# A change to a kernel

A Trainium2 kernel in Tile for eight cores. Each change is traced through the code before it is run; then its result is given, and at the end why.

## The inputs

From the reference program:

~~~python
kernel_name = 'mk_sandwich_d2_jaxref_r8_ad774d'
~~~

The reference program's inputs, by name, type and shape, before any split over the cores:

~~~text
L0_attn_hidden_states: bfloat16 [8, 256, 256]
L0_attn_w_qkv: bfloat16 [256, 768]
L0_attn_b_qkv: bfloat16 [768]
L0_attn_w_proj: bfloat16 [256, 256]
L0_attn_b_proj: bfloat16 [256]
L0_ffn_router_w: bfloat16 [256, 64]
L0_ffn_router_bias: bfloat16 [64]
L0_ffn_wg: bfloat16 [64, 256, 64]
L0_ffn_wu: bfloat16 [64, 256, 64]
L0_ffn_wd: bfloat16 [64, 64, 256]
L0_ffn_swg: bfloat16 [2, 256, 256]
L0_ffn_swu: bfloat16 [2, 256, 256]
L0_ffn_swd: bfloat16 [2, 256, 256]
L1_attn_W_in: bfloat16 [9248, 256]
L1_attn_conv_w: bfloat16 [512, 1, 4]
L1_attn_conv_b: bfloat16 [512]
L1_attn_A_log: bfloat16 [32]
L1_attn_D_param: bfloat16 [512]
L1_attn_dt_bias: bfloat16 [32]
L1_attn_W_out: bfloat16 [256, 512]
L1_ffn_W0: bfloat16 [1024, 256]
L1_ffn_bias0: bfloat16 [1024]
L1_ffn_W1: bfloat16 [256, 1024]
L1_ffn_bias1: bfloat16 [256]
~~~

## The kernel

This version passes the check below.

~~~python
import math
import numpy as np
import ml_dtypes
from concourse import mybir
import concourse.bass as bass
BF = mybir.dt.bfloat16
F32 = mybir.dt.float32
ACTF = mybir.ActivationFunctionType
ALU = mybir.AluOpType
AX = mybir.AxisListType
def input_shard_spec():
    return {"L0_attn_hidden_states": (("core_a", "core_b", "hbm"), None, None)}
def _consts():
    bf = ml_dtypes.bfloat16
    ident = np.eye(128, dtype=np.float32)
    q = np.arange(128)
    mask = np.where(q[None, :] <= q[:, None], 0.0, -1.0e30).astype(np.float32)
    rows = np.zeros((2, 1280), np.float32)
    rows[0, 0:256] = 1.0
    rows[1, 0:256] = np.arange(256)
    slopes = np.float32([2.0 ** (-0.5 * (i + 1)) for i in range(16)])
    for h in range(16):
        r = slopes[h]
        for s in range(3):
            v = np.float32(np.asarray(r, bf))
            rows[0, 256 + 32 * h + 17 + s] = v
            r = np.float32(r - v)
            rows[1, 768 + 32 * h + 17 + s] = 1.0
        rows[0, 768 + 32 * h + 16] = 1.0
    eh = np.zeros((128, 32), np.float32)
    for s in range(3):
        for h in range(32):
            eh[(0, 64, 96)[s] + h, h] = 1.0
    big = np.concatenate([ident, mask, eh], axis=1).astype(bf)
    rows = rows.astype(bf)
    tri = (q[:, None] <= q[None, :]).astype(np.float32)
    tri2 = (q[:, None] > q[None, :]).astype(np.float32)
    return big, rows, np.concatenate([tri, tri2], axis=1).astype(np.float32)
def kernel(tc, ins, outs):
    nc = tc.nc
    out = outs[0]
    PE, V, A, G = nc.tensor, nc.vector, nc.scalar, nc.gpsimd
    cb_np, row_np, tri_np = _consts()
    row_d = nc.inline_tensor(row_np, name="kconst_row")
    cb_d = nc.inline_tensor(cb_np, name="kconst_bf")
    tri_d = nc.inline_tensor(tri_np, name="kconst_f32")
    def bcast(ap1d, n):
        return bass.AP(tensor=ap1d.tensor, offset=ap1d.offset, ap=[[0, 128], [1, n]])
    from contextlib import ExitStack
    with ExitStack() as es:
        wp = es.enter_context(tc.tile_pool(name="wp", bufs=1))
        sp = es.enter_context(tc.tile_pool(name="sp", bufs=2))
        sm = es.enter_context(tc.tile_pool(name="sm", bufs=2))
        rot = es.enter_context(tc.tile_pool(name="rot", bufs=4))
        pw = es.enter_context(tc.tile_pool(name="pw", bufs=4, space=bass.MemoryType.PSUM))
        pp = es.enter_context(tc.tile_pool(name="pp", bufs=1, space=bass.MemoryType.PSUM))
        pa = es.enter_context(tc.tile_pool(name="pa", bufs=2, space=bass.MemoryType.PSUM))
        def wk(dt=F32):
            return pw.tile([128, 512 if dt == F32 else 1024], dt, name="wk", tag="wk")
        def pk(t, dt=F32):
            return pp.tile([128, 512 if dt == F32 else 1024], dt, name=f"pk{t}", tag=f"pk{t}")
        def acc():
            return pa.tile([128, 512], F32, name="acc", tag="acc")
        def warm(ps, n):
            for _ in range(n):
                PE.matmul(ps[:], ident, zer[:, 0:1].broadcast_to([128, 512]), start=True, stop=True, skip_group_check=True)
        x_in = ins["L0_attn_hidden_states"]
        cst = wp.tile([128, 288], BF, name="cst")
        rowc = wp.tile([128, 1280], BF, name="rowc")
        bA = wp.tile([128, 1024], BF, name="bA")
        wqkv = wp.tile([128, 2, 768], BF, name="wqkv")
        va = wp.tile([128, 2, 16, 17], BF, name="va")
        mhalf = wp.tile([128, 1], F32, name="mhalf")
        bB = wp.tile([128, 1824], BF, name="bB")
        zer = wp.tile([128, 272], BF, name="zer")
        wqp = wp.tile([128, 2, 16, 32], BF, name="wqp", tag="at_wqp")
        wkp = wp.tile([128, 2, 16, 32], BF, name="wkp", tag="at_wkp")
        npads = [wp.tile([128, 512], BF, name=f"npad{t}") for t in range(2)]
        xball = wp.tile([128, 2, 256], BF, name="xball")
        xb = [xball[:, t, :] for t in range(2)]
        nc.sync.dma_start(out=xball[:], in_=x_in[0].rearrange("(t p) n -> p t n", t=2))
        nc.sync.dma_start(out=wqkv[:], in_=ins["L0_attn_w_qkv"].rearrange("(k p) n -> p k n", k=2))
        G.memset(mhalf[:], -0.5)
        G.memset(rowc[:], 0.0)
        V.memset(wkp[:], 0.0)
        V.memset(bA[:], 0.0)
        V.memset(wqp[:], 0.0)
        A.dma_start(out=cst[:], in_=cb_d[:, :])
        nc.sync.dma_start(out=rowc[0:2, :], in_=row_d[:, :])
        nc.sync.dma_start(out=bA[0:1, 0:768], in_=ins["L0_attn_b_qkv"].rearrange("(o n) -> o n", o=1))
        nc.sync.dma_start(out=bA[0:1, 768:1024], in_=ins["L0_attn_b_proj"].rearrange("(o n) -> o n", o=1))
        A.preload_act_table_set("exp_and_others")
        V.memset(zer[:], 0.0)
        G.memset(bB[:], 0.0)
        ident, mask, eh = cst[:, 0:128], cst[:, 128:256], cst[:, 256:288]
        posrow, browq, browk = rowc[:, 0:256], rowc[:, 256:768], rowc[:, 768:1280]
        onesrow = rowc[:, 0:128]
        wproj = wp.tile([128, 2, 256], BF, name="wproj")
        nc.sync.dma_start(out=wproj[:], in_=ins["L0_attn_w_proj"].rearrange("(k p) n -> p k n", k=2))
        rw = wp.tile([128, 2, 64], BF, name="rw")
        nc.sync.dma_start(out=rw[:], in_=ins["L0_ffn_router_w"].rearrange("(p k) n -> p k n", k=2))
        rbias = wp.tile([128, 64], BF, name="rbias")
        nc.sync.dma_start(out=rbias[:], in_=bcast(ins["L0_ffn_router_bias"][:], 64))
        alog = wp.tile([128, 32], BF, name="alog")
        nc.sync.dma_start(out=alog[:], in_=bcast(ins["L1_attn_A_log"][:], 32))
        Win = ins["L1_attn_W_in"]
        cw = wp.tile([128, 512, 4], BF, name="cw")
        wvT = wp.tile([128, 2, 512], BF, name="wvT")
        nc.sync.dma_start(out=cw[:].rearrange("p a b -> p (a b)"), in_=bcast(ins["L1_attn_conv_w"][:, :, :].flatten(), 2048))
        nc.sync.dma_start_transpose(out=wvT[:], in_=Win[0:512, :])
        swg = wp.tile([128, 2, 2, 256], BF, name="swg")
        nc.sync.dma_start(out=swg[:], in_=ins["L0_ffn_swg"].rearrange("s (p k) f -> p s k f", k=2))
        swu = wp.tile([128, 2, 2, 256], BF, name="swu")
        nc.sync.dma_start(out=swu[:], in_=ins["L0_ffn_swu"].rearrange("s (p k) f -> p s k f", k=2))
        swd = wp.tile([128, 4, 256], BF, name="swd")
        nc.sync.dma_start(out=swd[:], in_=ins["L0_ffn_swd"].rearrange("s (m p) d -> p (s m) d", p=128))
        NCH = 8
        NTANH = 3
        wg, wu, wd = [], [], []
        for c in range(NCH):
            a = wp.tile([128, 8, 2, 64], BF, name=f"wg{c}")
            nc.sync.dma_start(out=a[:], in_=ins["L0_ffn_wg"][8 * c:8 * c + 8].rearrange("e (p k) f -> p e k f", k=2))
            b = wp.tile([128, 8, 2, 64], BF, name=f"wu{c}")
            nc.sync.dma_start(out=b[:], in_=ins["L0_ffn_wu"][8 * c:8 * c + 8].rearrange("e (p k) f -> p e k f", k=2))
            d = wp.tile([128, 4, 256], BF, name=f"wd{c}")
            nc.sync.dma_start(out=d[:], in_=ins["L0_ffn_wd"][8 * c:8 * c + 8].rearrange("(m e) f d -> (e f) m d", e=2))
            wg.append(a)
            wu.append(b)
            wd.append(d)
        tri = wp.tile([128, 256], F32, name="tri")
        nc.sync.dma_start(out=tri[:], in_=tri_d[:, :])
        Dbc = wp.tile([128, 512], BF, name="Dbc")
        nc.sync.dma_start(out=Dbc[:], in_=bcast(ins["L1_attn_D_param"][:], 512))
        for nm, o, n in (("L1_attn_conv_b", 0, 512), ("L1_attn_dt_bias", 512, 32), ("L1_ffn_bias0", 544, 1024), ("L1_ffn_bias1", 1568, 256)):
            nc.sync.dma_start(out=bB[0:1, o:o + n], in_=ins[nm].rearrange("(o n) -> o n", o=1))
        wgtT = wp.tile([128, 2, 512], BF, name="wgtT")
        nc.sync.dma_start_transpose(out=wgtT[:], in_=Win[512:1024, :])
        wdtT = wp.tile([128, 2, 32], BF, name="wdtT")
        nc.sync.dma_start_transpose(out=wdtT[:], in_=Win[9216:9248, :])
        wBT, wCT = [], []
        for c in range(4):
            a = wp.tile([128, 2, 1024], BF, name=f"wBT{c}", tag=f"wBTt{c}")
            nc.sync.dma_start_transpose(out=a[:], in_=Win[1024 + 1024 * c:2048 + 1024 * c, :])
            b = wp.tile([128, 2, 1024], BF, name=f"wCT{c}")
            nc.sync.dma_start_transpose(out=b[:], in_=Win[5120 + 1024 * c:6144 + 1024 * c, :])
            wBT.append(a)
            wCT.append(b)
        woT = wp.tile([128, 4, 256], BF, name="woT")
        nc.sync.dma_start_transpose(out=woT[:], in_=ins["L1_attn_W_out"][:, :])
        w0T = []
        w1T = []
        for k in range(2):
            a = wp.tile([128, 1, 1024], BF, name=f"w0T{k}")
            nc.sync.dma_start_transpose(out=a[:], in_=ins["L1_ffn_W0"][:, 128 * k:128 * k + 128])
            w0T.append(a[:, 0, :])
            a = wp.tile([128, 4, 256], BF, name=f"w1T{k}")
            nc.sync.dma_start_transpose(out=a[:], in_=ins["L1_ffn_W1"][:, 512 * k:512 * k + 512])
            w1T.append(a)
        qT = wp.tile([128, 4, 256], BF, name="qT", tag="at_qT")
        kT = wp.tile([128, 4, 256], BF, name="kT", tag="at_kT")
        def rstd(mv):
            rs = sm.tile([128, 1], F32, name="rs", tag="rs", bufs=4)
            ve = sm.tile([128, 1], F32, name="ve", tag="ve", bufs=4)
            V.tensor_scalar(ve[:], mv[:, 1:2], 1e-5, None, op0=ALU.add)
            G.tensor_tensor(rs[:], ve[:], mhalf[:], op=ALU.pow)
            return rs
        def stats(src):
            st = sm.tile([128, 6], F32, name="st", tag="st", bufs=4)
            V.bn_stats(out=st[:], in_=src)
            mv = sm.tile([128, 2], F32, name="mv", tag="mv", bufs=4)
            V.bn_aggr(out=mv[:], in_=st[:])
            return mv, rstd(mv)
        def norm(src, dst):
            mv, rs = stats(src)
            V.tensor_scalar(dst, src, mv[:, 0:1], rs[:], op0=ALU.subtract, op1=ALU.mult)
        def post(y, xold, name):
            mv, rs = stats(y)
            tmp = sp.tile([128, 256], F32, name="lnt", tag="lnt")
            V.tensor_scalar(tmp[:], y, mv[:, 0:1], None, op0=ALU.subtract)
            xn = sp.tile([128, 256], F32, name=name, tag="x2" if name == "x2" else "x13")
            V.scalar_tensor_tensor(xn[:], tmp[:], rs[:], xold, op0=ALU.mult, op1=ALU.add)
            return xn
        def transT(t, src_aps, dst, eng, ps=None):
            ps = pk(t, BF) if ps is None else ps
            n = len(src_aps)
            for i, s in enumerate(src_aps):
                PE.transpose(ps[:, 128 * i:128 * i + 128], s, ident)
            o = ps[:, 0:128 * n].rearrange("p (k n) -> p k n", k=n)
            if eng is A:
                A.copy(dst, o)
            else:
                V.tensor_copy(dst, o)
        def v4(ps):
            return ps[:].rearrange("p (a b) -> p a b", a=4)
        wj = wp.tile([128, 4, 2, 512], BF, name="wj")
        aexp = wp.tile([128, 32], F32, name="aexp")
        def attn(t):
            T = slice(128 * t, 128 * t + 128)
            def banks(diag, lhs, rhs):
                bks = [wk() for _ in range(4)]
                if diag:
                    for i in range(4):
                        PE.matmul(v4(bks[i]), lhs, rhs.rearrange("p (o n) -> p o n", o=1).broadcast_to([128, 4, 128]), start=True, stop=True)
                return bks
            if t == 0:
                b1 = banks(True, ident, mask)
            xn = sp.tile([128, 256], BF, name="xn1", tag="xn", bufs=3)
            mv, rs = stats(xb[t])
            yield
            V.tensor_scalar(xn[:], xb[t], mv[:, 0:1], rs[:], op0=ALU.subtract, op1=ALU.mult)
            xT = sp.tile([128, 2, 128], BF, name="x1T", tag="xT", bufs=4)
            transT(t, [xn[:, 0:128], xn[:, 128:256]], xT[:], V)
            yield
            def vproj():
                ps = pk(1 - t)
                for k in range(2):
                    PE.matmul(ps[:, 0:256], xT[:, k, :], wqkv[:, k, 512:768], start=(k == 0), stop=False)
                PE.matmul(ps[:, 0:256], onesrow, bA[:, 512:768], start=False, stop=True)
                A.copy(va[:, t, :, 0:16], ps[:, 0:256].rearrange("p (h d) -> p h d", h=16))
            for (w, br, dst) in ((wkp, browk, kT), (wqp, browq, qT)):
                ps = pk(0 if w is wkp else 1)
                for m in range(4):
                    o = ps[:, 128 * m:128 * m + 128]
                    for k in range(2):
                        PE.matmul(o, w[:, k, 4 * m:4 * m + 4, :], xT[:, k, :], start=(k == 0), stop=False)
                    PE.matmul(o, br[:, 128 * m:128 * m + 128], posrow[:, T], start=False, stop=True)
                A.copy(dst[:, :, T], v4(ps))
                if t == 1 and w is wqp:
                    vproj()
                yield
            mx = []
            blocks = [(kt, i) for kt in range(t + 1) for i in range(4)]
            bks = {}
            def score(n):
                kt, i = blocks[n]
                K = slice(128 * kt, 128 * kt + 128)
                if t == 0:
                    bk = b1[i]
                else:
                    bk = pk(i % 2)
                    if kt == t:
                        warm(bk, 1 if i in (0, 1) else 0)
                        PE.matmul(v4(bk), ident, mask.rearrange("p (o n) -> p o n", o=1).broadcast_to([128, 4, 128]), start=True, stop=True)
                for m in range(4):
                    R = slice(32 * i, 32 * i + 32)
                    PE.matmul(bk[:, 128 * m:128 * m + 128], qT[R, m, T], kT[R, m, K], start=(kt != t), stop=True, skip_group_check=True)
                bks[n] = bk
            def reduce(n):
                kt, i = blocks[n]
                if i == 0:
                    mx.append(sm.tile([128, 4, 4], F32, name="nm", tag="nm"))
                V.tensor_reduce(mx[kt][:, :, i], v4(bks.pop(n)), axis=AX.X, op=ALU.max, negate=True)
            if t == 0:
                for n in range(4):
                    score(n)
                    reduce(n)
                yield
                vproj()
                yield
            else:
                score(0)
                yield
                for n in range(8):
                    if n < 7:
                        score(n + 1)
                    reduce(n)
                    yield
            if t == 0:
                b2 = banks(True, mask, ident)
            npad = npads[t]
            dst = npad[:].rearrange("p (a b) -> p a b", a=16)[:, :, 16]
            if t == 0:
                V.tensor_copy(dst, mx[0][:].rearrange("p a b -> p (a b)"))
            else:
                V.tensor_tensor(dst, mx[0][:].rearrange("p a b -> p (a b)"), mx[1][:].rearrange("p a b -> p (a b)"), op=ALU.min)
            yield
            if t == 1:
                b2 = banks(True, mask, ident)
            ps = pa.tile([128, 1024], BF, name="npT", tag="acc") if t == 0 else pk(1, BF)
            for m in range(4):
                PE.transpose(ps[:, 128 * m:128 * m + 128], npad[:, 128 * m:128 * m + 128], ident)
            q2 = sp.tile([128, 4, 128], BF, name="q2", tag="w1k", bufs=4)
            V.tensor_tensor(q2[:], qT[:, :, T], ps[:, 0:512].rearrange("p (a b) -> p a b", a=4), op=ALU.add)
            yield
            av = acc()
            PE.matmul(av[:, 0:272], ident, zer[:], start=True, stop=True, skip_group_check=True)
            blocks2 = [(kt, i) for kt in range(t, -1, -1) for i in range(4)]
            n = len(blocks2)
            ps_ = {}
            for idx in range(n + 4):
                if idx < n:
                    kt, i = blocks2[idx]
                    K = slice(128 * kt, 128 * kt + 128)
                    bk = b2[i] if kt == t else wk()
                    for m in range(4):
                        R = slice(32 * i, 32 * i + 32)
                        PE.matmul(bk[:, 128 * m:128 * m + 128], kT[R, m, K], q2[R, m, :], start=(kt != t), stop=True, skip_group_check=True)
                    p = rot.tile([128, 4, 128], BF, name="P", tag="P", bufs=5)
                    A.activation(p[:], v4(bk), ACTF.Exp)
                    ps_[idx] = p
                if idx >= 4:
                    kt, i = blocks2[idx - 4]
                    p = ps_.pop(idx - 4)
                    for m in range(4):
                        h = 4 * m + i
                        PE.matmul(av[:, 17 * h:17 * h + 17], p[:, m, :], va[:, kt, h, :], start=False, stop=True, skip_group_check=True)
                if t == 1 and idx == 3:
                    warm(pk(1), 4)
                if t == 1 and idx == 5:
                    warm(pk(1), 2)
                if idx in ((0, 1, 2, 3, 5) if t == 0 else (3, 5, 7)):
                    yield
            yield
            av3 = av[:, 0:272].rearrange("p (h d) -> p h d", h=16)
            ri = sm.tile([128, 16], F32, name="ri", tag="ri")
            V.reciprocal(ri[:], av3[:, :, 16])
            at = sp.tile([128, 256], BF, name="at", tag="at")
            V.tensor_tensor(at[:].rearrange("p (h d) -> p h d", h=16), av3[:, :, 0:16], ri[:].rearrange("p (h o) -> p h o", o=1).broadcast_to([128, 16, 16]), op=ALU.mult)
            yield
            if t == 1:
                warm(pk(1), 2)
            aT = sp.tile([128, 2, 128], BF, name="aT", tag="xT", bufs=4)
            transT(t, [at[:, 0:128], at[:, 128:256]], aT[:], V, wk(BF) if t == 0 else pk(1, BF))
            yield
            y = pk(t)
            for k in range(2):
                PE.matmul(y[:, 0:256], aT[:, k, :], wproj[:, k, :], start=(k == 0), stop=False)
            PE.matmul(y[:, 0:256], onesrow, bA[:, 768:1024], start=False, stop=True)
            mv, rs = stats(y[:, 0:256])
            tmp = sp.tile([128, 256], F32, name="lnt", tag="lnt")
            V.tensor_scalar(tmp[:], y[:, 0:256], mv[:, 0:1], None, op0=ALU.subtract)
            yield
            xn = sp.tile([128, 256], F32, name="x1", tag="x13")
            V.scalar_tensor_tensor(xn[:], tmp[:], rs[:], xb[t], op0=ALU.mult, op1=ALU.add)
            X1[t] = xn
            yield
        def moe(t):
            x1 = X1[t]
            xn = sp.tile([128, 256], BF, name="xn2", tag="xn", bufs=3)
            mv, rs = stats(x1[:])
            if t == 1:
                yield
            V.tensor_scalar(xn[:], x1[:], mv[:, 0:1], rs[:], op0=ALU.subtract, op1=ALU.mult)
            xn_k = xn[:].rearrange("p (n k) -> p k n", k=2)
            xT = sp.tile([128, 2, 128], BF, name="x2T", tag="xT", bufs=4)
            transT(t, [xn_k[:, 0, :], xn_k[:, 1, :]], xT[:], V)
            yield
            lg = pk(t)
            for k in range(2):
                PE.matmul(lg[:, 0:64], xT[:, k, :], rw[:, k, :], start=(k == 0), stop=(k == 1))
            sel = sm.tile([128, 64], F32, name="sel", tag="sel")
            V.tensor_tensor(sel[:], lg[:, 0:64], rbias[:], op=ALU.add)
            m8 = sm.tile([128, 8], F32, name="m8", tag="m8")
            V.max(m8[:], sel[:])
            nmx = sm.tile([128, 1], F32, name="nmx", tag="nmx")
            V.tensor_reduce(nmx[:], lg[:, 0:64], axis=AX.X, op=ALU.max, negate=True)
            ee = sm.tile([128, 64], F32, name="ee", tag="ee")
            A.activation(ee[:], lg[:, 0:64], ACTF.Exp, bias=nmx[:])
            em = sm.tile([128, 64], F32, name="em", tag="em")
            ssum = sm.tile([128, 1], F32, name="ssum", tag="ssum")
            V.scalar_tensor_tensor(em[:], sel[:], m8[:, 3:4], ee[:], op0=ALU.is_ge, op1=ALU.mult, accum_out=ssum[:])
            rsum = sm.tile([128, 1], F32, name="rsum", tag="rsum")
            V.reciprocal(rsum[:], ssum[:])
            cmb = sm.tile([128, 64], F32, name="cmb", tag="cmb")
            V.tensor_scalar(cmb[:], em[:], rsum[:], None, op0=ALU.mult)
            yield
            y = acc()
            order = [NCH] + list(range(NCH))
            hs = {}
            for ci in range(NCH + 2):
                if ci <= NCH:
                    c = order[ci]
                    g, u = wk(), wk()
                    for (ps, w, sw) in ((g, wg, swg), (u, wu, swu)):
                        for k in range(2):
                            rhs = w[c][:, :, k, :] if c < NCH else sw[:, :, k, :]
                            PE.matmul(ps[:], xT[:, k, :], rhs, start=(k == 0), stop=(k == 1))
                    sg = rot.tile([128, 512], BF, name="sg", tag="ra0")
                    gu = rot.tile([128, 512], BF, name="gu", tag="rb")
                    if t == 0 and ci < NTANH:
                        th = rot.tile([128, 512], F32, name="th", tag="th", bufs=1)
                        A.activation(th[:], g[:], ACTF.Tanh, scale=0.5)
                        yield
                        V.scalar_tensor_tensor(sg[:], th[:], 1.0, g[:], op0=ALU.add, op1=ALU.mult)
                        V.scalar_tensor_tensor(gu[:], sg[:], 0.5, u[:], op0=ALU.mult, op1=ALU.mult)
                    else:
                        A.activation(sg[:], g[:], ACTF.Silu)
                        V.tensor_tensor(gu[:], sg[:], u[:], op=ALU.mult)
                    if c < NCH:
                        h = rot.tile([128, 512], BF, name="h", tag="rc")
                        G.tensor_tensor(h[:].rearrange("p (e f) -> p e f", e=8), gu[:].rearrange("p (e f) -> p e f", e=8), cmb[:, 8 * c:8 * c + 8].rearrange("p (e o) -> p e o", o=1).broadcast_to([128, 8, 64]), op=ALU.mult)
                    else:
                        h = gu
                    hs[ci] = h
                if ci > 0:
                    c = order[ci - 1]
                    h = hs.pop(ci - 1)
                    hT = rot.tile([128, 4, 128], BF, name="hT", tag="P", bufs=5)
                    transT(t, [h[:, 128 * j:128 * j + 128] for j in range(4)], hT[:], A if ci % 2 or (t == 0 and ci <= NTANH) else V, wk(BF) if t == 0 and ci < NTANH else None)
                    for j in range(4):
                        rhs = wd[c][:, j, :] if c < NCH else swd[:, j, :]
                        PE.matmul(y[:, 0:256], hT[:, j, :], rhs, start=(ci == 1 and j == 0), stop=(ci == NCH + 1 and j == 3))
                yield
            X2[t] = post(y[:, 0:256], x1[:], "x2")
            yield
        x3T = wp.tile([128, 2, 259], BF, name="x3T")
        BT0 = [wp.tile([128, 8, 128], BF, name=f"BT0_{i}", tag=f"at_{n}") for i, n in enumerate(("wqp", "wkp", "qT", "kT"))]
        mst = {}
        c3s = [wp.tile([128, 128], BF, name=f"c3_{t}") for t in range(2)]
        def mamba(t):
            x2 = X2[t]
            xn = sp.tile([128, 256], BF, name="xn3", tag="xn", bufs=3)
            norm(x2[:], xn[:])
            o0 = 3 + 128 * t
            transT(t, [xn[:, 0:128], xn[:, 128:256]], x3T[:, :, o0:o0 + 128], V)
            xt = [x3T[:, k, o0:o0 + 128] for k in range(2)]
            yield
            dps = pk(t)
            for k in range(2):
                PE.matmul(dps[:, 0:32], xt[k], wdtT[:, k, :], start=(k == 0), stop=False)
            PE.matmul(dps[:, 0:32], onesrow, bB[:, 512:544], start=False, stop=True)
            z = sm.tile([128, 32], F32, name="z", tag="z")
            V.tensor_copy(z[:], dps[:, 0:32])
            vps = pk(t)
            for j in range(4):
                for k in range(2):
                    PE.matmul(vps[:], x3T[:, k, 128 * t + j:128 * t + j + 128], wj[:, j, k, :], start=(j == 0 and k == 0), stop=False)
            PE.matmul(vps[:], onesrow, bB[:, 0:512], start=False, stop=True)
            yield
            gps = wk()
            for k in range(2):
                PE.matmul(gps[:], xt[k], wgtT[:, k, :], start=(k == 0), stop=(k == 1))
            val = sp.tile([128, 512], BF, name="val", tag="val")
            gate = sp.tile([128, 512], BF, name="gate", tag="gate")
            for (ps, dst) in ((vps, val), (gps, gate)):
                if t == 0:
                    A.activation(dst[:], ps[:], ACTF.Silu)
                else:
                    xm = rot.tile([128, 512], F32, name="xm", tag="th", bufs=1)
                    V.tensor_scalar(xm[:], ps[:], -80.0, None, op0=ALU.max)
                    A.activation(xm[:], xm[:], ACTF.Exp, scale=-1.0)
                    A.activation(xm[:], xm[:], ACTF.Ln, bias=1.0)
                    A.activation(xm[:], xm[:], ACTF.Exp, scale=-1.0)
                    V.tensor_tensor(dst[:], ps[:], xm[:], op=ALU.mult)
            ab = sm.tile([128, 32], F32, name="ab", tag="ab")
            A.activation(ab[:], z[:], ACTF.Abs)
            yield
            stt = {}
            def proj(g):
                c, o = g // 2, 512 * (g % 2)
                bp, cp = wk(), wk()
                for (ps, w) in ((bp, wBT), (cp, wCT)):
                    for j in range(4):
                        for k in range(2):
                            PE.matmul(ps[:, 128 * j:128 * j + 128], w[c][:, k, o + 128 * j:o + 128 * j + 128], xt[k], start=(k == 0), stop=(k == 1))
                if t == 0:
                    BT = BT0[g // 2][:, 4 * (g % 2):4 * (g % 2) + 4, :]
                else:
                    BT = rot.tile([128, 4, 128], BF, name="BT", tag="BT", bufs=3)[:]
                A.copy(BT, v4(bp))
                CT = rot.tile([128, 4, 128], BF, name="CT", tag=f"ra{t}", bufs=4 - t)
                A.copy(CT[:], v4(cp))
                stt[g] = (BT, CT)
            if t == 0:
                A.preload_act_table_set("natural_log_exp_and_others")
            e1 = sm.tile([128, 32], F32, name="e1", tag="e1")
            A.activation(e1[:], ab[:], ACTF.Exp, scale=-1.0)
            proj(0)
            l1 = sm.tile([128, 32], F32, name="l1", tag="l1")
            A.activation(l1[:], e1[:], ACTF.Ln, bias=1.0)
            dt = sm.tile([128, 32], F32, name="dt", tag="dt")
            V.scalar_tensor_tensor(dt[:], z[:], 0.0, l1[:], op0=ALU.max, op1=ALU.add)
            ld = sm.tile([128, 4, 32], F32, name="ld", tag="ld")
            V.scalar_tensor_tensor(ld[:], dt[:].rearrange("p (o h) -> p o h", o=1).broadcast_to([128, 4, 32]), -1.0, aexp[:].rearrange("p (o h) -> p o h", o=1).broadcast_to([128, 4, 32]), op0=ALU.mult, op1=ALU.mult)
            cps = pk(t)
            PE.matmul(cps[:, 128:256], ld[:].rearrange("p a h -> p (a h)"), tri[:, 0:128], start=True, stop=True)
            PE.matmul(cps[:, 0:32], tri[:, 0:128], ld[:, 0, :], start=True, stop=True)
            PE.matmul(cps[:, 32:64], tri[:, 128:256], ld[:, 0, :], start=True, stop=True)
            c3 = c3s[t]
            V.tensor_copy(c3[:], cps[:, 128:256])
            r1 = sm.tile([128, 128], F32, name="r1", tag="r1", bufs=1)
            V.tensor_tensor(r1[64:128, :], cps[64:128, 128:256], c3[64:128, :], op=ALU.subtract)
            cum = sm.tile([128, 64], F32, name="cum", tag="cum")
            V.tensor_copy(cum[:], cps[:, 0:64])
            V.tensor_copy(c3[64:128, :], r1[64:128, :])
            V.tensor_tensor(c3[96:128, :], r1[96:128, :], c3[96:128, :], op=ALU.subtract)
            yield
            cms = {}
            def cmask(g):
                cm = rot.tile([128, 4, 128], F32, name="cm", tag="cm", bufs=2)
                G.affine_select(cm[:], cum[:, 4 * g:4 * g + 4].rearrange("p (h o) -> p h o", o=1).broadcast_to([128, 4, 128]), [[0, 4], [1, 128]], ALU.is_ge, 1.0e30, base=0, channel_multiplier=-1)
                cms[g] = cm
            if t == 0:
                cmask(0)
            proj(1)
            dv = sp.tile([128, 512], BF, name="dv", tag="w1k", bufs=4)
            G.tensor_tensor(dv[:], val[:], Dbc[:], op=ALU.mult)
            if t == 0:
                cmask(1)
                es0 = sm.tile([128, 32], F32, name="es0", tag="es0")
                A.activation(es0[:], cum[:, 32:64], ACTF.Exp)
                vs = wp.tile([128, 512], BF, name="vs")
                V.tensor_tensor(vs[:].rearrange("p (h d) -> p h d", h=32), val[:].rearrange("p (h d) -> p h d", h=32), es0[:].rearrange("p (h o) -> p h o", o=1).broadcast_to([128, 32, 16]), op=ALU.mult)
                mst["vs"] = vs
            else:
                ec = sm.tile([128, 32], F32, name="ec", tag="ec")
                A.activation(ec[:], cum[:, 0:32], ACTF.Exp)
                ge = sp.tile([128, 512], BF, name="ge", tag="ge", bufs=1)
                G.tensor_tensor(ge[:].rearrange("p (h d) -> p h d", h=32), gate[:].rearrange("p (h d) -> p h d", h=32), ec[:].rearrange("p (h o) -> p h o", o=1).broadcast_to([128, 32, 16]), op=ALU.mult)
            yield
            if t == 1:
                cmask(0)
                cmask(1)
            Y = acc()
            PE.matmul(Y[:], ident, dv[:], start=True, stop=True, skip_group_check=True)
            if t == 1:
                Yo = acc()
                PE.matmul(Yo[:], ident, zer[:, 0:1].broadcast_to([128, 512]), start=True, stop=True, skip_group_check=True)
            Ls = {}
            yTs = []
            parts = ((0, 256), (256, 128), (384, 128))
            ygs = {}
            def part(q):
                c0, w = parts[q]
                C = slice(c0, c0 + w)
                yg = sp.tile([128, 256], BF, name="yg", tag="yg")
                if t == 0:
                    V.tensor_tensor(yg[:, 0:w], Y[:, C], gate[:, C], op=ALU.mult)
                else:
                    y1 = sp.tile([128, 256], F32, name="y1", tag="y1", bufs=1)
                    V.tensor_tensor(y1[:, 0:w], Yo[:, C], ge[:, C], op=ALU.mult)
                    y2 = sp.tile([128, 256], F32, name="y2", tag="y2", bufs=1)
                    V.tensor_tensor(y2[:, 0:w], Y[:, C], gate[:, C], op=ALU.mult)
                    V.tensor_tensor(yg[:, 0:w], y1[:, 0:w], y2[:, 0:w], op=ALU.add)
                ygs[q] = yg
            def partT(q):
                n = parts[q][1] // 128
                yg = ygs.pop(q)
                yT = sp.tile([128, 2, 128], BF, name="yT", tag="yT", bufs=4)
                transT(t, [yg[:, 128 * i:128 * i + 128] for i in range(n)], yT[:, 0:n, :], V, wk(BF))
                yTs.extend(yT[:, i, :] for i in range(n))
            for gi in range(9):
                if gi < 8:
                    g = gi
                    db = pk(t)
                    for j in range(4):
                        h = 4 * g + j
                        PE.matmul(db[:, 128 * j:128 * j + 128], eh[:, h:h + 1].broadcast_to([128, 128]), c3[:], start=True, stop=True)
                    df = rot.tile([128, 4, 128], F32, name="df", tag="df", bufs=2)
                    V.tensor_tensor(df[:], v4(db), cms.pop(g)[:], op=ALU.subtract)
                    if g + 2 < 8:
                        cmask(g + 2)
                    L = rot.tile([128, 4, 128], BF, name="L", tag="rb")
                    A.activation(L[:], df[:], ACTF.Exp)
                    Ls[g] = L
                if gi > 0:
                    g = gi - 1
                    BT, CT = stt.pop(g)
                    L = Ls.pop(g)
                    cbp = wk()
                    for j in range(4):
                        PE.matmul(cbp[:, 128 * j:128 * j + 128], BT[:, j, :], CT[:, j, :], start=True, stop=True)
                    M = rot.tile([128, 4, 128], BF, name="M", tag="P", bufs=5)
                    V.tensor_tensor(M[:], v4(cbp), L[:], op=ALU.mult)
                    if t == 1:
                        cop = wk()
                        for j in range(4):
                            PE.matmul(cop[:, 128 * j:128 * j + 128], BT0[g // 2][:, 4 * (g % 2) + j, :], CT[:, j, :], start=True, stop=True)
                        Mo = rot.tile([128, 4, 128], BF, name="Mo", tag="rc")
                        if g % 2 == 1:
                            A.copy(Mo[:], v4(cop))
                        else:
                            V.tensor_copy(Mo[:], v4(cop))
                    for j in range(4):
                        h = 4 * g + j
                        PE.matmul(Y[:, 16 * h:16 * h + 16], M[:, j, :], val[:, 16 * h:16 * h + 16], start=False, stop=True, skip_group_check=True)
                    if t == 1:
                        for j in range(4):
                            h = 4 * g + j
                            PE.matmul(Yo[:, 16 * h:16 * h + 16], Mo[:, j, :], mst["vs"][:, 16 * h:16 * h + 16], start=False, stop=True, skip_group_check=True)
                if gi + 2 < 8:
                    proj(gi + 2)
                if gi >= 7:
                    partT(gi - 7)
                if gi in (6, 7):
                    part(gi - 6)
                yield
            part(2)
            partT(2)
            yo = pk(t)
            for i in range(4):
                PE.matmul(yo[:, 0:256], yTs[i], woT[:, i, :], start=(i == 0), stop=(i == 3))
            X3[t] = post(yo[:, 0:256], x2[:], "x3")
            yield
        every = [wp.tile([128, 8, 256], BF, name=f"every{t}", tag=f"wBTt{t}") for t in range(2)]
        mine = wp.tile([128, 2, 256], BF, name="mine")
        def ffn(t):
            x3 = X3[t]
            xn = sp.tile([128, 256], BF, name="xn4", tag="xn", bufs=3)
            norm(x3[:], xn[:])
            xT = sp.tile([128, 2, 128], BF, name="x4T", tag="xT", bufs=4)
            transT(t, [xn[:, 0:128], xn[:, 128:256]], xT[:], V)
            hT = []
            yield
            for g in range(2):
                ps = wk()
                for j in range(4):
                    n = 4 * g + j
                    o = ps[:, 128 * j:128 * j + 128]
                    for k in range(2):
                        PE.matmul(o, w0T[k][:, 128 * n:128 * n + 128], xT[:, k, :], start=(k == 0), stop=False)
                    PE.matmul(o, bB[:, 544 + 128 * n:544 + 128 * n + 128], onesrow, start=False, stop=True)
                hh = rot.tile([128, 4, 128], BF, name="hT", tag="P", bufs=5)
                A.activation(hh[:], v4(ps), ACTF.Gelu)
                hT.append(hh)
                yield
            y = pk(t)
            for n in range(8):
                PE.matmul(y[:, 0:256], hT[n // 4][:, n % 4, :], w1T[n // 4][:, n % 4, :], start=(n == 0), stop=False)
            PE.matmul(y[:, 0:256], onesrow, bB[:, 1568:1824], start=False, stop=True)
            if t == 0:
                warm(wk(), 6)
            yield
            mv, rs = stats(y[:, 0:256])
            tmp = sp.tile([128, 256], F32, name="lnt", tag="lnt")
            V.tensor_scalar(tmp[:], y[:, 0:256], mv[:, 0:1], None, op0=ALU.subtract)
            V.scalar_tensor_tensor(mine[:, t, :], tmp[:], rs[:], x3[:], op0=ALU.mult, op1=ALU.add)
            yield
        X1, X2, X3 = {}, {}, {}
        def run(g, n=1000):
            for _ in range(n):
                if next(g, "end") == "end":
                    return
        gens = {"a": [attn(0), attn(1)], "m": [moe(0), moe(1)], "s": [mamba(0), mamba(1)], "f": [ffn(0), ffn(1)]}
        def go(spec):
            for w in spec.split():
                run(gens[w[0]]["AB".index(w[1])], int(w[2:] or 1))
        ET = mybir.EngineType
        with tc.manual_schedule(engines={ET.Activation, ET.Pool, ET.DVE}):
            go("aA1 aB1 aA1")
            for k in range(2):
                V.tensor_copy(wkp[:, k, :, 0:16], wqkv[:, k, 256:512].rearrange("p (h d) -> p h d", h=16))
                A.mul(wqp[:, k, :, 0:16], wqkv[:, k, 0:256].rearrange("p (h d) -> p h d", h=16), 1.0 / 16.0)
            V.tensor_copy(browk[0:1].rearrange("p (h c) -> p h c", h=16)[:, :, 0:16], bA[0:1, 256:512].rearrange("p (h d) -> p h d", h=16))
            A.mul(browq[0:1].rearrange("p (h c) -> p h c", h=16)[:, :, 0:16], bA[0:1, 0:256].rearrange("p (h d) -> p h d", h=16), 1.0 / 16.0)
            G.memset(va[:], 1.0)
            for t in range(2):
                G.memset(npads[t][:], 0.0)
            G.memset(x3T[:, :, 0:3], 0.0)
            A.activation(aexp[:], alog[:], ACTF.Exp)
            go("aB1 aA2 aB1")
            for j in range(4):
                for k in range(2):
                    G.tensor_tensor(wj[:, j, k, :], wvT[:, k, :], cw[:, :, j], op=ALU.mult)
        with tc.manual_schedule(engines={ET.Activation, ET.Pool, ET.DVE, ET.PE}):
            go("aA1 aB1 aA1 aB1 aA1 aB1 aA1 aB1 aA2 aB1 aA2 aB1 aA1 aB1 aA1 aA1 aB1 aA1 aB1 aB1 aB1 aA1 aB1 aA1 aB1 mA1 aB1")
            go("mA1 aB1 mA1 aB3 mA1 aB1 mA1 aB1 mB1 mA1 mA1 mB1 mB1 mA1 mB1")
        with tc.manual_schedule(engines={ET.Activation}):
            go("mA1 mB1 mA1 mB1 mA1 mB1 mA1 mB1 mA1 mB1 mA1 mB1 mA2 sA1 mB9 sA3")
        go("sA1 sB1 sA1 sB1 sA2 sB1 sA1 sB1 sA1 sB1 sA4 sB1 sA1 sB2 fA1 sB4")
        with tc.manual_schedule(engines={ET.Activation}):
            go("sB1")
        with tc.manual_schedule(engines={ET.Activation, ET.DVE, ET.PE}):
            go("sB1 fA1 sB1 fA2 fB1 fA9 fB9")
        with tc.collective(replica_groups=[list(range(8))], shared_outs=[every[0][:], every[1][:]], sems=2) as cc:
            s0, s1 = cc.sems
            for t, s in ((0, s0), (1, s1)):
                cc.remote_dma_broadcast_einops(every[t][:], mine[:, t], remote_sem=s, repeat="R p f -> S p R f")
            for t, s in ((0, s0), (1, s1)):
                cc.wait_inc(s, 16, acquire=[every[t][:]])
        for t in range(2):
            nc.sync.dma_start(out=out[:, 128 * t:128 * t + 128, :].rearrange("r p f -> p r f"), in_=every[t][:])
~~~

## The check

Each version is built for the chip and then run in the instruction-level simulator with its race detector on. The run must end, and the outputs must be finite and agree with the reference within bounds. A version can fail by a data race, a semaphore race, a deadlock, NaN or inf, wrong values, a read of memory that it has not written, or a refusal by the build. The simulator fills memory that was never written with NaN and refuses most reads of bytes that still belong to an earlier tile. Tile gives a tile its slot at its first write; tiles of one tag take their slots in the order in which the code first writes them, while other ready work may be reordered; a deadlock over slots is found when the kernel is built.

## Change 1, to the kernel above

~~~diff
--- before.py
+++ after.py
@@ -487,7 +487,7 @@
             yield
             cms = {}
             def cmask(g):
-                cm = rot.tile([128, 4, 128], F32, name="cm", tag="cm", bufs=2)
+                cm = rot.tile([128, 4, 128], F32, name="cm", tag=f"cm{t}", bufs=1)
                 G.affine_select(cm[:], cum[:, 4 * g:4 * g + 4].rearrange("p (h o) -> p h o", o=1).broadcast_to([128, 4, 128]), [[0, 4], [1, 128]], ALU.is_ge, 1.0e30, base=0, channel_multiplier=-1)
                 cms[g] = cm
             if t == 0:
@@ -496,7 +496,6 @@
             dv = sp.tile([128, 512], BF, name="dv", tag="w1k", bufs=4)
             G.tensor_tensor(dv[:], val[:], Dbc[:], op=ALU.mult)
             if t == 0:
-                cmask(1)
                 es0 = sm.tile([128, 32], F32, name="es0", tag="es0")
                 A.activation(es0[:], cum[:, 32:64], ACTF.Exp)
                 vs = wp.tile([128, 512], BF, name="vs")
@@ -510,12 +509,9 @@
             yield
             if t == 1:
                 cmask(0)
-                cmask(1)
             Y = acc()
             PE.matmul(Y[:], ident, dv[:], start=True, stop=True, skip_group_check=True)
-            if t == 1:
-                Yo = acc()
-                PE.matmul(Yo[:], ident, zer[:, 0:1].broadcast_to([128, 512]), start=True, stop=True, skip_group_check=True)
+            Mos = []
             Ls = {}
             yTs = []
             parts = ((0, 256), (256, 128), (384, 128))
@@ -548,8 +544,8 @@
                         PE.matmul(db[:, 128 * j:128 * j + 128], eh[:, h:h + 1].broadcast_to([128, 128]), c3[:], start=True, stop=True)
                     df = rot.tile([128, 4, 128], F32, name="df", tag="df", bufs=2)
                     V.tensor_tensor(df[:], v4(db), cms.pop(g)[:], op=ALU.subtract)
-                    if g + 2 < 8:
-                        cmask(g + 2)
+                    if g + 1 < 8:
+                        cmask(g + 1)
                     L = rot.tile([128, 4, 128], BF, name="L", tag="rb")
                     A.activation(L[:], df[:], ACTF.Exp)
                     Ls[g] = L
@@ -567,14 +563,19 @@
                         for j in range(4):
                             PE.matmul(cop[:, 128 * j:128 * j + 128], BT0[g // 2][:, 4 * (g % 2) + j, :], CT[:, j, :], start=True, stop=True)
                         Mo = rot.tile([128, 4, 128], BF, name="Mo", tag="rc")
-                        if g % 2 == 1:
+                        Mos.append((g, Mo))
+                        if g % 2 == 1 or g == 6:
                             A.copy(Mo[:], v4(cop))
                         else:
                             V.tensor_copy(Mo[:], v4(cop))
                     for j in range(4):
                         h = 4 * g + j
                         PE.matmul(Y[:, 16 * h:16 * h + 16], M[:, j, :], val[:, 16 * h:16 * h + 16], start=False, stop=True, skip_group_check=True)
-                    if t == 1:
+                    if t == 1 and gi == 3:
+                        Yo = acc()
+                        PE.matmul(Yo[:], ident, zer[:, 0:1].broadcast_to([128, 512]), start=True, stop=True, skip_group_check=True)
+                    while t == 1 and gi >= 3 and Mos:
+                        g, Mo = Mos.pop(0)
                         for j in range(4):
                             h = 4 * g + j
                             PE.matmul(Yo[:, 16 * h:16 * h + 16], Mo[:, j, :], mst["vs"][:, 16 * h:16 * h + 16], start=False, stop=True, skip_group_check=True)
@@ -657,7 +658,7 @@
             go("mA1 aB1 mA1 aB3 mA1 aB1 mA1 aB1 mB1 mA1 mA1 mB1 mB1 mA1 mB1")
         with tc.manual_schedule(engines={ET.Activation}):
             go("mA1 mB1 mA1 mB1 mA1 mB1 mA1 mB1 mA1 mB1 mA1 mB1 mA2 sA1 mB9 sA3")
-        go("sA1 sB1 sA1 sB1 sA2 sB1 sA1 sB1 sA1 sB1 sA4 sB1 sA1 sB2 fA1 sB4")
+        go("sA1 sB1 sA1 sB1 sA2 sB1 sA1 sB1 sA1 sB1 sA1 sB1 sA1 sB1 sA1 sB1 sA2 sB1 fA1 sB3")
         with tc.manual_schedule(engines={ET.Activation}):
             go("sB1")
         with tc.manual_schedule(engines={ET.Activation, ET.DVE, ET.PE}):
~~~

### Trace

1. Hunks in order.
 - `cm`: tag "cm" with bufs=2 becomes `cm{t}` with bufs=1.
 - `cmask(1)` is dropped from the t=0 branch and from the t=1 preamble.
 - `Yo` and its zeroing matmul leave the preamble; a list `Mos` appears.
 - Prefetch distance in the loop drops from `g + 2` to `g + 1`.
 - `Mo` copies are queued in `Mos`; the g=6 copy moves to ScalarE; `Yo` (tag "acc", pool `pa`, 2 banks) is first written at gi=3 and a `while` drains `Mos`.
 - The schedule string for sA, sB and fA is re-interleaved.

2. Space. `cm` is [128,4,128] F32, which is 2048 bytes per partition. Two slots of one tag become one slot in each of two tags: 4096 bytes both before and after. Nothing grows.

3. Segments of `mamba`. The yields come after: 1 transpose, 2 vps, 3 ab, 4 c3, 5 dv, then segment 6+gi for gi=0..8, and segment 15 for `part(2)` and x3. Before the changed string, sA has run 1 (`sA1`) plus 3 (`sA3`), so 4 segments.
 New string: sA5, sB1, sA6, sB2, sA7-8, sB3, sA9, sB4, sA10, sB5, sA11, sB6, sA12, sB7, sA13, sB8, sA14-15, sB9, fA1, sB10-12. Then come sB13, sB14, fA, sB15. Both generators get all 15 segments. fA1 reads `X3[0]`, set in sA15, which precedes it.

4. Is every mask written before it is popped? For t=0, segment 5 runs `cmask(0)`. In segment 6, gi=0 pops key 0, then `if g + 1 < 8: cmask(g + 1)` makes key 1. At gi=3, key 3 is popped and key 4 made. At gi=7, key 7 is popped and none is made. For t=1, `cmask(0)` runs at the head of segment 6, ahead of the loop. Every key exists once.

5. Can the single slot block itself? `cmask(g+1)` needs the slot that `V.tensor_tensor(df[:], v4(db), cms.pop(g)[:], ...)` still reads. That read stands earlier in the code and depends on `db` and `df`, not on the new mask. Pool then waits for the DVE read, and the next DVE read waits for Pool. The chain alternates forward without a cycle. With a tag per t, one half's masks never queue behind the other's. `cum` is in `sm` with 2 bufs, so both halves' `cum` stay live.

6. Does `Yo` get a slot? The "acc" users in code order are: y of moe(0), y of moe(1), Y of mamba(0) at sA6, Y of mamba(1) at sB6, Yo at sB9. Both moe generators reach `post` before the string, so the first two are releasable. At sB6, Y(0) and Y(1) fill the two slots. Y(0) is last read by `part(2)` in sA15, which now precedes sB9. At sB9 a slot therefore frees without depending on any later code. Previously the request stood at sB6, ahead of that read, so the new placement is easier.

7. Does the deferred accumulation see the right data? At gi=1, `Mos` gets (0, Mo0); at gi=2, (1, Mo1); at gi=3, (2, Mo2). Then `gi == 3` writes all 512 columns of `Yo` with a start=True zero product, and the loop drains g=0, 1, 2. The matmuls use h=0..3, 4..7, 8..11, with start=False after the bits have been set, so they add. At gi=4 the list holds only (3, Mo3); at gi=8 only (7, Mo7). All 32 heads are added exactly once.

8. The drain rebinds `g`, `Mo` and `h`. Does later code use the changed values? After the drain come `proj(gi + 2)`, `partT(gi - 7)` and `part(gi - 6)`, all using gi. The last popped g also equals gi-1. The Y matmuls, which use `4 * g + j`, stand before the drain. The next trip sets g afresh.

9. `Mo` uses tag "rc" in `rot`, with 4 bufs. At gi=3, three are live (0, 1, 2), and all are consumed in that same segment. Mo3 at gi=4 takes a fourth slot or a released one. The earlier users are moe's `h` tiles, finished by mB9. Could Yo's wait hold Mo0..2 and block a fourth? Of the `Mo` tiles only Mo0..2 stand before `Yo` in code order, and "rc" has 4 slots; the read that ends the wait in step 6 is in mamba(0), which never allocates "rc".

10. Is `Yo` complete when read? `part(0)` at gi=6 reads columns 0:256, heads 0..15, g=0..3; by then g up to 5 has been added. `part(1)` at gi=7 reads 256:384, g=4 and 5; g=6 is already in. `part(2)` runs after gi=8. `Yo` is a local of `mamba` captured by `part` and assigned at gi=3, so the name is bound at the first call.

11. The finer interleaving touches other shared tags. Those listed here are checked, some with live counts.
 - "rb": L(g) lives from segment gi to gi+1, one per half plus the new one, under 4.
 - "P", "df" and "wk" are consumed inside their segment.
 - "ra1" and "BT" (3 bufs): after gi=0, proj(2) holds 0, 1, 2; gi=1 consumes 0 before proj(3) asks. This is independent of Mos, since `cop` is still computed at once.
 - "yT" (4 bufs) and "yg" (2): t=0 ends at sA15, while t=1 starts parts at sB12.
 - "pk0" and "pk1" are separate by t; vps(1), written in sB2 and read in sB3, has only t=0 work between.
 - "x13": X1 tiles are finished before x3 of t=0.

12. Cross-half reads. `BT0[g // 2]` is written by proj of mamba(0), the last being proj(7) at gi=5, sA11. Its first reader is `cop` at sB7. `mst["vs"]` is written in sA5 and first read at sB9. Both are written ahead in code order.

13. `if g % 2 == 1 or g == 6: A.copy(Mo[:], v4(cop))` falls at gi=7, which is sB13, where ScalarE order is fixed. The code order there is L(7) Exp, then this copy. Its cop comes from CT(6), copied in sB10 at gi=4 and so issued earlier. ScalarE reading fp32 PSUM and writing bf16 SBUF is legal by the Trainium skill's PSUM page, which limits only narrow writes into PSUM. No table is needed beyond copy, and the skill's ScalarE page says cheap functions, copy among them, are in every set.

14. PSUM bits. The PSUM page says a first_mm clears the bits of its whole bank and quadrants. `Yo`'s zeroing matmul hits only Yo's own bank; Y(1), halfway through its accumulation at gi=3, is in the other slot and thus another bank. Yo's bank was Y(0)'s, whose reads are finished through the slot release. No partial sum is lost.

15. Weighing. No count disagrees, and serial code order is feasible for every tag. The riskiest new access is the late first write of `Yo` into Y(0)'s bank; it closes on `sA2 sB1`, which places `part(2)` of mamba(0) before sB9. The next riskiest is the single-slot mask, closed by the pop standing before `cmask(g + 1)`. The forecast is a pass; the remaining doubt lies in how unseen scheduling treats the new interleaving.

Verdict before the run: it passes the check (chance of passing: 90 in 100).

### Result

The version passed the check.

## Why change 1 passed

A near version deadlocked:

~~~text
concourse.bass_interp.DeadlockException: Deadlock detected!
Tile cm_1692 (needed by I-1693, InstTensorScalarAffineSelect from kernel.py::491) is waiting for a slot of tag 'cm' (without tag= or offset=, a tile's tag is its name) of pool 'rot' (bufs=2); all of that tag's slots are held by cm_1581, cm_1654.
Tile pk1_1759 (needed by I-1760, InstMatmult from kernel.py::546) is waiting for a slot of tag 'pk1' (without tag= or offset=, a tile's tag is its name) of pool 'pp' (bufs=1); all of that tag's slots are held by pk1_1702.
[cut]
~~~

From that version to this one:

~~~diff
--- before.py
+++ after.py
@@ -488,5 +488,5 @@
             cms = {}
             def cmask(g):
-                cm = rot.tile([128, 4, 128], F32, name="cm", tag="cm", bufs=2)
+                cm = rot.tile([128, 4, 128], F32, name="cm", tag=f"cm{t}", bufs=1)
                 G.affine_select(cm[:], cum[:, 4 * g:4 * g + 4].rearrange("p (h o) -> p h o", o=1).broadcast_to([128, 4, 128]), [[0, 4], [1, 128]], ALU.is_ge, 1.0e30, base=0, channel_multiplier=-1)
                 cms[g] = cm
@@ -497,5 +497,4 @@
             G.tensor_tensor(dv[:], val[:], Dbc[:], op=ALU.mult)
             if t == 0:
-                cmask(1)
                 es0 = sm.tile([128, 32], F32, name="es0", tag="es0")
                 A.activation(es0[:], cum[:, 32:64], ACTF.Exp)
@@ -511,5 +510,4 @@
             if t == 1:
                 cmask(0)
-                cmask(1)
             Y = acc()
             PE.matmul(Y[:], ident, dv[:], start=True, stop=True, skip_group_check=True)
@@ -547,6 +545,6 @@
                     df = rot.tile([128, 4, 128], F32, name="df", tag="df", bufs=2)
                     V.tensor_tensor(df[:], v4(db), cms.pop(g)[:], op=ALU.subtract)
-                    if g + 2 < 8:
-                        cmask(g + 2)
+                    if g + 1 < 8:
+                        cmask(g + 1)
                     L = rot.tile([128, 4, 128], BF, name="L", tag="rb")
                     A.activation(L[:], df[:], ACTF.Exp)
~~~

The easiest place to break was the mask tag `cm`, because the new string places `sB1` (segment 6 of t=1) between segments 11 and 12 of t=0.

In the near version the tag is shared with `bufs=2` and prefetches `cmask(g + 2)`. After segment 11 of t=0, masks 6 and 7 fill both slots. Counting the printed ids makes cm_1581 and cm_1654 likely those two, and cm_1692 likely t=1's `cmask(0)`.

Mask 6 is freed only by t=0's `df` write in segment 12. Tag "df" is also shared (`bufs=2`), and tiles of one tag are first written in code order. The t=1 `df` of segment 6 therefore comes first, and it needs cm_1692. That closes the cycle, which the message does not print in full. The pk1_1759 line follows from it: pk1_1702 is likely the `db` whose reader is that blocked `df`.

Here `tag=f"cm{t}", bufs=1` lets t=1's first mask take its own slot whatever t=0 holds. `cmask(g + 1)` comes after `cms.pop(g)` is read, so one slot per half suffices. The order rule is in the check text; the slot facts are in the message.

The original kernel shared the tag too, but its `sA4` ran segments 11 to 14 of t=0 before t=1's segment 6.

On a chip. No chip run of this version is shown, and a pass in the simulator leaves that open.

The trace in hindsight. The forecast was right. Step 5 decided it: "With a tag per t, one half's masks never queue behind the other's". It did not trace how a shared tag would close a cycle through the code-order rule on "df"; step 11 passed "df" only as "consumed inside their segment". Step 15 ranked the late `Yo` as the riskiest access and the mask second; the near run failed on the mask.

One step is false. Step 6: "The "acc" users in code order are: y of moe(0)" leaves out `av` and `npT`, which attn writes earlier with that tag; its conclusion about `Yo` stands.

The pass settles step 15's doubt about the new interleaving for the build and simulator.

To carry over. When two interleaved generators share a rotating tag and the schedule string changes, list which prefetched tiles are unread at each switch, and where they fill the tag's slots and the other generator needs one, check that their readers do not stand behind the other generator's tiles in any other shared tag.
